# A change to a kernel

A Trainium2 kernel in raw Bass. Each change is traced through the code before it is run; then its result is given, and at the end why.

## The inputs

From the reference program:

~~~python
kernel_name = 'mk_flamingo_gated_d2_seqx_r8_e8e5f8'
~~~

The reference program's inputs, by name, type and shape:

~~~text
x: float32 [16, 64, 128]
ctx_1024: float32 [16, 64, 128]
mask_BxS2_ff1: float32 [16, 64]
g_xattn: float32 [2]
g_ffn: float32 [2]
L0_xattn_Wk: float32 [128, 128]
L0_xattn_bk: float32 [128]
L0_xattn_Wq: float32 [128, 128]
L0_xattn_bq: float32 [128]
L0_xattn_Wv: float32 [128, 128]
L0_xattn_bv: float32 [128]
L0_xattn_W1: float32 [128, 512]
L0_xattn_b1: float32 [512]
L0_xattn_W2: float32 [512, 128]
L0_xattn_b2: float32 [128]
L0_ffn_qweights: int32 [6, 128, 128]
L0_ffn_scales: float32 [6, 128, 8]
L0_ffn_biases: float32 [6, 128]
L0_ffn_lora_a: float32 [6, 32, 128]
L0_ffn_lora_b: float32 [6, 128, 32]
L0_ffn_ln_gamma: float32 [3, 128]
L0_ffn_ln_beta: float32 [3, 128]
L1_xattn_wq: float32 [128, 128]
L1_xattn_wk: float32 [128, 128]
L1_xattn_wv: float32 [128, 128]
L1_xattn_ln_gamma: float32 [128]
L1_xattn_ln_beta: float32 [128]
L1_xattn_dense_w: float32 [128, 128]
L1_xattn_dense_b: float32 [128]
L1_ffn_gate_w: float32 [8, 128]
L1_ffn_w1_stacked: float32 [8, 128, 704]
L1_ffn_w2_stacked: float32 [8, 352, 128]
~~~

## The kernel

This version passes the check below. Parts that the changes do not touch are left out, as marked.

~~~python
from contextlib import ExitStack
import concourse.bass as bass
from concourse import mybir
ALU = mybir.AluOpType
ACT = mybir.ActivationFunctionType
AX = mybir.AxisListType
F32 = mybir.dt.float32
BF16 = mybir.dt.bfloat16
I32 = mybir.dt.int32
U32 = mybir.dt.uint32
D = 128
S = 64
T = 8
HT = 4
HALF = 512
NH = 16
HD = 8
E = 8
INTER = 352
KC = [(0, 128), (128, 128), (256, 96)]
NEG = -1.0e30
R_BK, R_BQ, R_BV, R_B1, R_FB, R_FG, R_FBETA, R_LG, R_LB, R_GATE, R_MASK, R_END = 0, 1, 2, 3, 7, 13, 16, 19, 20, 21, 29, 37
KV_BANK = (5, 6, 7, 5)
def kv_batches(hf, g):
    return [8 * hf + 2 * m + g % 2 for m in (range(3), [3])[g // 2]]
def down_chain(hf):
    ffn = [(n, hf, i) for i in range(3) for n in ("y", "yT", "z")]
# ... lines 28 to 57 stand in the diff
    with ExitStack() as ctx:
        def sb(name, shape, dt=F32):
            return ctx.enter_context(nc.sbuf_tensor(name, shape, dt))
        def sem(name):
            return ctx.enter_context(nc.semaphore(name))
        ps = ctx.enter_context(nc.psum_tensor("ps", [128, 8, 512], F32))
        X = sb("X", [128, T, D])
        CX = sb("CX", [128, T, D])
        PR = sb("PR", [R_END, 128])
        PC = sb("PC", [128, R_END])
        wkqv = sb("wkqv", [128, 3, D])
        w1_sb = sb("w1_sb", [128, 4, D])
        w2_sb = sb("w2_sb", [128, 4, D])
        rows = sb("rows", [1, 8, D])
        bcast = sb("bcast", [128, 2, D])
# ... lines 73 to 78 left out
        wqkv1 = sb("wqkv1", [128, 3, D])
        dw_sb = sb("dw_sb", [128, D])
        ew1 = sb("ew1", [128, 2, 2 * INTER])
        ew2 = sb("ew2", [128, 2, 3, D])
        ident = sb("ident", [128, 128])
        identb = sb("identb", [128, 128], BF16)
        causal = sb("causal", [128, 8, S], BF16)
        hm = sb("hm", [128, NH])
        hmT = sb("hmT", [NH, 128])
        blk = sb("blk", [128, NH, HD])
        par = sb("par", [128, NH, HD])
        pairsel = sb("pairsel", [128, 4])
        neghalf = sb("neghalf", [128, HT])
        ones = sb("ones", [1, 128])
        iota8 = sb("iota8", [128, 8])
        XN = sb("XN", [128, T, D])
        XT = sb("XT", [128, 2, HALF])
# ... lines 96 to 102 stand in the diff
        mx = sb("mx", [128, 2, NH])
        sm = sb("sm", [128, 2, NH])
        rc = sb("rc", [128, 2, NH])
        rT = sb("rT", [NH, 2, 128])
        o0 = sb("o0", [128, 2, 2, S])
        o1 = sb("o1", [128, 2, 2, S])
        o2 = sb("o2", [128, 2, 2, S])
        AT = sb("AT", [128, 2, HALF])
        hE = P[0:64].rearrange("p a h s -> p (a h s)").rearrange("p (f n e) -> p f n e", f=2, e=HD)
# ... lines 112 to 117 left out
        YN = sb("YN", [128, T, D])
        gT = AT
        kp = sb("kp", [128, T, D])
        vx = sb("vx", [128, T, 132])
        kvx = sb("kvx", [128, 16, 144])
        zz = sb("zz", [128, 4, 2, NH])
        AO = CX
        kn, vn = AO, YN
        bst = sb("bst", [128, HT, 6])
        NLN = len(LN_SMALL)
# ... lines 128 to 132 left out
        topi = sb("topi", [128, T, 8], U32)
        topf = sb("topf", [128, T, 8])
        dl = sb("dl", [128, T])
        el = sb("el", [128, T])
        den = sb("den", [128, T])
        tw = sb("tw", [128, T, 2])
# ... lines 139 to 152 stand in the diff
            "params", "ctxT", "v", "x1T", "k", "q", "lbT", "weT", "k1", "v1", "kv", "scores", "probsT", "heads",
            "recT", "up", "down", "x2T", "y", "yT", "z", "x3T", "q1", "q1T", "att", "hE", "attT", "dense",
# ... lines 155 to 172 stand in the diff
                     (R_FB, 6, fbias), (R_FG, 3, ln_g), (R_FBETA, 3, ln_b), (R_LG, 1, row(lg1)),
                     (R_LB, 1, row(lb1)), (R_GATE, 8, gate_w), (R_MASK, 8, mask.rearrange("(t b) s -> t (b s)", b=2))]
# ... lines 175 to 201 stand in the diff
            sp.dma_start(gts[:, 2:4], g_ffn.partition_broadcast(128)).then_inc(ld["gates"], 16)
            def load_expert(e, slot):
                sp.dma_start(ew1[:, slot, :], w1s[e]).then_inc(ld_e[slot], 16)
                w2e = w2s[e]
                sp.dma_start(ew2[:, slot, 0:2, :], w2e[0:256, :].rearrange("(c p) d -> p c d", p=128)).then_inc(ld_e[slot], 16)
                sp.dma_start(ew2[0:96, slot, 2, :], w2e[256:352, :]).then_inc(ld_e[slot], 16)
            load_expert(0, 0)
            load_expert(1, 1)
            with sp.Fori(1, E // 2) as i:
                for slot in range(2):
                    sp.wait_ge(F["oe"], 2 * i + slot - 1)
                    load_expert(2 * i + slot, slot)
            with sp.Fori(0, E // 2) as i:
                for slot in range(2):
                    sp.wait_ge(F["oe"], 2 * i + slot + E - 1)
                    load_expert(2 * i + slot, slot)
            ov = out.rearrange("(t b) s d -> (b s) t d", b=2)
            for hf in range(2):
                sp.wait_ge(M["oe_read"], E * (hf + 1))
                sp.dma_start(ov[:, HT * hf:HT * hf + HT, :], X[:, HT * hf:HT * hf + HT, :]).then_inc(stored, 16)
            sp.wait_ge(stored, 32)
        @block.gpsimd
        def _(pool):
            g = nc.gpsimd
            n = [0]
            def link(ins):
# ... lines 228 to 270 stand in the diff
                for t in range(HT):
                    last = pe.transpose(ps[:, bank, 128 * t:128 * t + 128], src[:, t, :], ident[:])
                last.then_inc(out_sem, 1)
            def tiles(t, hf):
                return t[:, HT * hf:HT * hf + HT, :]
            def tokens_out(bank, srcT, weights, bias_row=None, extra=()):
                for t in range(HT):
# ... lines 278 to 281 left out
                    for k, (l, r) in enumerate(pairs):
                        last = pe.matmul(o, l, r, start=(k == 0), stop=(k == len(pairs) - 1))
                return last
            def params():
                pe.wait_ge(pool_step, 2)
                pe.wait_ge(ld["pr"], 16 * 11)
# ... lines 288 to 295 stand in the diff
                pe.wait_ge(M["x1T_sb"], hf + 1)
                if hf == 1:
                    pe.wait_ge(M["vm_sb"], 3)
                pe.matmul(ps[:, (1, 6)[hf], :], wkqv[:, 0, :], XT[:, hf, :], start=True, stop=True).then_inc(F["k"], 1)
                pe.matmul(ps[:, (2, 7)[hf], :], wkqv[:, 1, :], XT[:, hf, :], start=True, stop=True).then_inc(F["q"], 1)
            def ctxT(hf):
                pe.wait_ge(ld["ctx"], 16)
# ... lines 303 to 308 stand in the diff
                    src = CT[:, c // 2, (4 * (c % 2) + b) * S:(4 * (c % 2) + b) * S + S]
                    for dup in range(2):
                        last = pe.matmul(ps[64 * dup:64 * dup + 64, (5, 6, 7, 3)[c], 128 * b:128 * b + 128], src,
                                         wkqv[:, 2, :], start=True, stop=True)
                last.then_inc(F["v"], 1)
            def weights():
                pe.wait_ge(ld["q"], 64)
                pe.wait_ge(M["k_sb"], 2)
                for n in range(6):
                    last = pe.transpose(ps[0:32, 5 + n // 4, 128 * (n % 4):128 * (n % 4) + 128], lb_sb[:, n, :], ident[:])
                last.then_inc(F["lbT"], 1)
                pe.wait_ge(M["lbT_sb"], 1)
                pe.wait_ge(M["wdq_sb"], 1)
                for n in range(6):
                    o = ps[:, 5 + n // 4, 128 * (n % 4):128 * (n % 4) + 128]
                    pe.matmul(o, wdq[:, n, :], ident[:], start=True, stop=False)
                    last = pe.matmul(o, la_sb[:, n, :], lbT[:, n, :], start=False, stop=True)
                last.then_inc(F["weT"], 1)
            def k1(hf):
# ... lines 328 to 345 stand in the diff
                        pe.wait_ge(M["kvx_sb"], n - 2 if g else n)
                    for k, b in enumerate(kv_batches(hf, g)):
                        h0 = 64 * (b % 2)
                        last = pe.matmul(ps[:, KV_BANK[g], 132 * k:132 * k + 130], kp[h0:h0 + 64, b // 2, :],
                                         vx[h0:h0 + 64, b // 2, 0:130], start=True, stop=True)
                    last.then_inc(F["kv"], 1)
            def S_(t):
# ... lines 353 to 361 stand in the diff
                    pe.matmul(ps[:, hb, :], identb[:], causal[:].rearrange("p a s -> p (a s)"), start=True, stop=False)
# ... lines 363 to 371 stand in the diff
                    if n >= 2:
                        pe.wait_ge(M["probsT_sb"], n - 1)
                    else:
                        pe.wait_ge(M["vm_sb"], 4)
                    for k in range(4):
                        pr = 4 * gq + k
# ... lines 378 to 383 stand in the diff
                pe.transpose(ps[0:NH, 4, 0:128], rc[:, t % 2, :], ident[:]).then_inc(F["recT"], 1)
                pe.wait_ge(M["recT_sb"], t + 1)
                pe.matmul(ps[:, 4, 128:256], hmT[:], rT[:, t % 2, :], start=True, stop=True)
                pe.wait_ge(M["probsT_sb"], 2 * t + 2)
                for b in range(2):
                    for r in range(4):
                        last = pe.matmul(ps[32 * r:32 * r + 32, 4, 256 + 128 * b:384 + 128 * b],
                                         Vm[:, 2 * t + b, 32 * r:32 * r + 32],
                                         PT[:, t % 2, 2 * r:2 * r + 2, 64 * b:64 * b + 64], start=True, stop=True)
                last.then_inc(F["heads"], 1)
            def up(hf):
                pe.wait_ge(ld["mlp"], 32)
                pe.wait_ge(M["AT_sb"], 4 * hf + 4)
                if hf == 0:
                    pe.wait_ge(M["kvx_sb"], 8)
                for j in range(4):
                    if j == 3:
                        pe.wait_ge(M["up_sb"], 4 * hf + 1)
# ... lines 402 to 408 stand in the diff
                        pe.matmul(o, H1[:, j, 128 * t:128 * t + 128], w2_sb[:, j, :], start=(j == 0), stop=False)
                    last = pe.matmul(o, ones[:], rows[:, 0, :], start=False, stop=True)
                last.then_inc(F["down"], 1)
            def x2T(hf):
                pe.wait_ge(M["x2"], hf + 1)
                transposes(dbank(hf, 2), tiles(XN, hf), F["x2T"])
            def y(hf, i):
                pe.wait_ge(M["z_sb" if i else "x2T_sb"], nth("z", hf, i - 1) + 1 if i else hf + 1)
                tokens_out(dbank(hf, 0), hT[:, hf, :], weT[:, 2 * i, :], rows[:, 1 + i, :]).then_inc(F["y"], 1)
            def yT(hf, i):
                pe.wait_ge(M["yn"], nth("yT", hf, i) + 1)
                transposes(dbank(hf, 1), tiles(YN, hf), F["yT"])
# ... lines 421 to 429 left out
                transposes(dbank(hf, 0), tiles(XN, hf), F["x3T"])
# ... lines 431 to 435 left out
                transposes(dbank(hf, 2), tiles(YN, hf), F["q1T"])
# ... lines 437 to 460 left out
                transposes(dbank(hf, 0), tiles(XN, hf), F["x4T"])
            def gate(hf):
                pe.wait_ge(M["x4T_sb"], hf + 1)
                for t in range(HT):
                    last = pe.matmul(ps[:, dbank(hf, 1), 8 * t:8 * t + 8], XT[:, hf, 128 * t:128 * t + 128],
                                     PC[:, R_GATE:R_GATE + 8], start=True, stop=True)
                last.then_inc(F["gate"], 1)
            def chunk(c, slot, j, hf):
                k0, kn = KC[j]
# ... lines 470 to 474 left out
            def products(r, slot):
                pe.wait_ge(M["act_sb"], 3 * r + 4)
                pe.wait_ge(M["oe_read"], r)
                for t in range(HT):
                    for j, (k0, kn) in enumerate(KC):
# ... lines 480 to 486 stand in the diff
                    chunk_first()
# ... lines 488 to 493 stand in the diff
                pe.wait_ge(M["act_sb"], 3 * r + 4)
                if r > 0:
                    pe.wait_ge(M["oe_read"], r)
                for t in range(HT):
                    for j, (k0, kn) in enumerate(KC):
                        last = pe.matmul(ps[:, 7, 128 * t:128 * t + 128], am[0:kn, slot, j, 128 * t:128 * t + 128],
                                         ew2[0:kn, slot, j, :], start=(j == 0), stop=(j == 2))
                last.then_inc(F["oe"], 1)
# ... lines 502 to 505 left out
            def rounds():
                pe.wait_ge(ld_e[0], 48 * (E // 2 + 1))
                pe.wait_ge(M["x4T_sb"], 2)
                chunk(3 * E, 0, 0, 1)
                with pe.Fori(0, E // 2 - 1) as i:
                    for slot in range(2):
                        r = 2 * i + (E + slot)
                        chunk(3 * r + 1, slot, 1, 1)
                        chunk(3 * r + 2, slot, 2, 1)
                        pe.wait_ge(ld_e[1 - slot], 48 * i + 48 * (E // 2 + 1 + slot))
# ... lines 516 to 525 stand in the diff
        @block.scalar
        def _(act):
            a = nc.scalar
            def evacuate(dst, src, want, count, done):
                act.wait_ge(F[want], count)
                a.copy(dst, src).then_inc(M[done], 1)
            def ctxT(hf):
                evacuate(CT[:, hf, :], ps[:, 3 + hf, :], "ctxT", hf + 1, "ctxT_sb")
            def x1(hf):
                evacuate(XT[:, hf, :], ps[:, (0, 5)[hf], :], "x1T", hf + 1, "x1T_sb")
            def kq(hf):
                act.wait_ge(M["params_sb"], 1)
                act.wait_ge(F["k"], hf + 1)
                a.activation(kT[:, hf, :], ps[:, (1, 6)[hf], :], ACT.Identity, bias=PC[:, R_BK:R_BK + 1]).then_inc(M["k_sb"], 1)
                act.wait_ge(F["q"], hf + 1)
                a.activation(qT[:, hf, :], ps[:, (2, 7)[hf], :], ACT.Identity, bias=PC[:, R_BQ:R_BQ + 1]).then_inc(M["q_sb"], 1)
            def weights():
                for dst, src, want, done in ((lbT, ps[0:32], "lbT", "lbT_sb"), (weT, ps, "weT", "weT_sb")):
                    act.wait_ge(F[want], 1)
                    a.copy(dst[:, 0:4, :].rearrange("p n d -> p (n d)"), src[:, 5, :])
                    a.copy(dst[:, 4:6, :].rearrange("p n d -> p (n d)"), src[:, 6, 0:256]).then_inc(M[done], 1)
# ... lines 547 to 559 stand in the diff
            def up(hf):
                if hf == 1:
                    act.wait_ge(F["down"], 1)
                for j in range(4):
                    act.wait_ge(F["up"], 4 * hf + j + 1)
                    a.activation(H1[:, j, :], ps[:, dbank(hf, j % 3), :], ACT.Gelu,
                                 bias=PC[:, R_B1 + j:R_B1 + j + 1]).then_inc(M["up_sb"], 1)
            def down(hf):
                if hf == 0:
                    act.wait_ge(ld["gates"], 32)
                    a.activation(tg[:], gts[:], ACT.Tanh).then_inc(M["tanh_sb"], 1)
            def x2T(hf):
                evacuate(hT[:, hf, :], ps[:, dbank(hf, 2), :], "x2T", hf + 1, "x2T_sb")
            def yT(hf, i):
# ... lines 574 to 587 left out
            def attT(hf):
                act.wait_ge(F["attT"], hf + 1)
                for b in range(2):
                    last = a.copy(AT[:, hf, :].rearrange("c (t b h q) -> c b q t h", t=HT, b=2, h=NH)[:, b],
                                  ps[:, dbank(hf, 1), 256 * b:256 * b + 256].rearrange("c (q t h) -> c q t h", q=4, t=HT))
                last.then_inc(M["attT_sb"], 1)
            def x4T(hf):
                evacuate(XT[:, hf, :], ps[:, dbank(hf, 0), :], "x4T", hf + 1, "x4T_sb")
            def route(hf):
                act.wait_ge(M["dlog"], hf + 1)
                a.activation(el[:, HT * hf:HT * hf + HT], dl[:, HT * hf:HT * hf + HT], ACT.Exp).then_inc(M["el_sb"], 1)
            def silu(c, par_, j):
                kn = KC[j][1]
# ... lines 601 to 616 stand in the diff
        @block.vector
        def _(dve):
            v = nc.vector
            n = [0]
            ln = [0]
            def link(ins):
                n[0] += 1
                ins.then_inc(dve_step, 1)
                dve.wait_ge(dve_step, n[0])
            def stats(src):
                for t in range(HT):
                    ins = v.bn_stats(bst[:, t, :], src[:, t, :])
                link(ins)
                for t in range(HT):
                    ins = v.bn_aggr(mv[:, ln[0], t, :], bst[:, t, :])
                ins.then_inc(M["ln_var"], 1)
                ln[0] += 1
                dve.wait_ge(M["ln_var"], ln[0])
                return ln[0] - 1
            def normalize(i, src, dst):
                dve.wait_ge(M["ln_rstd"], i + 1)
                for t in range(HT):
                    ins = v.tensor_scalar(dst[:, t, :], src[:, t, :], mv[:, i, t, 0:1], rstd[:, i, t:t + 1],
                                          ALU.subtract, ALU.mult)
                return ins
            def tiles(t, hf):
                return t[:, HT * hf:HT * hf + HT, :]
            def flat(t, hf):
                return tiles(t, hf).rearrange("p t d -> p (t d)")
            def bank(b):
                return ps[:, b, :].rearrange("p (t d) -> p t d", t=HT)
            ids = {}
            def params():
# ... lines 650 to 663 stand in the diff
                dve.wait_ge(F["v"], c + 1)
                v.tensor_tensor(Vm[:, 4 * c:4 * c + 4, :], ps[:, (5, 6, 7, 3)[c], :].rearrange("p (b d) -> p b d", b=4),
                                par[:].rearrange("p h d -> p (h d)").unsqueeze(1).to_broadcast([128, 4, 128]),
                                ALU.mult).then_inc(M["vm_sb"], 1)
# ... lines 668 to 670 left out
            def weights():
                dve.wait_ge(ld["q"], 64)
                link(v.tensor_copy(wf, qw_sb[:]))
                link(v.tensor_scalar(wf, wf, 1.0 / 7.5, -1.0, ALU.mult, ALU.add))
                v.tensor_tensor(wdq[:].rearrange("p n (g k) -> p (n g) k", g=8),
# ... lines 676 to 700 stand in the diff
                    bs = kv_batches(hf, g)
                    nb = len(bs)
                    kvb = ps[:, KV_BANK[g], 0:132 * nb].rearrange("p (b d) -> p b d", b=nb)
                    v.tensor_tensor(kvx[:, bs[0]:bs[-1] + 1:2, 0:D], kvb[:, :, 0:D],
                                    blk[:].rearrange("p h d -> p (h d)").unsqueeze(1).to_broadcast([128, nb, D]), ALU.mult)
                    for b in range(nb):
                        ins = v.tensor_scalar(kvx[:, bs[b], D:D + NH], hm[:], kvb[:, b, D:D + 1], None, ALU.mult)
                    ins.then_inc(M["kvx_sb"], 1)
            def S_(t):
                sc = ps[:, 0:2, :].rearrange("p u (h s) -> p (u h) s", s=S)
                dve.wait_ge(F["scores"], t + 1)
                link(v.tensor_reduce(mx[:, t % 2, :], sc, axis=AX.X, op=ALU.max))
                if t > 1:
                    dve.wait_ge(F["probsT"], 2 * t - 2)
# ... lines 715 to 727 stand in the diff
                if t > 1:
                    dve.wait_ge(M["AT_sb"], t - 1)
                    dve.wait_ge(M["heads_sb"], t - 1)
                ob = ps[:, 4, 256:512].rearrange("p (b j q) -> p b j q", b=2, j=2)
                link(v.tensor_scalar(o0[:, s], ob[:, :, 0, :], pairsel[:, 0:1], None, ALU.mult))
                link(v.scalar_tensor_tensor(o1[:, s], ob[:, :, 1, :], pairsel[:, 1:2], o0[:, s], ALU.mult, ALU.add))
                v.tensor_tensor(o2[:, s].rearrange("p b s -> p (b s)"), o1[:, s].rearrange("p b s -> p (b s)"),
                                ps[:, 4, 128:256], ALU.mult).then_inc(M["heads_sb"], 1)
            def add_gated(g, b, hf):
                link(v.scalar_tensor_tensor(flat(X, hf), ps[:, b, :], tg[:, g:g + 1], flat(X, hf), ALU.mult, ALU.add))
            def down(hf):
                dve.wait_ge(M["tanh_sb"], 1)
                dve.wait_ge(F["down"], hf + 1)
# ... lines 741 to 818 left out
            def gated(c, slot, j, par_):
                kn = KC[j][1]
                dve.wait_ge(M["silu"], c + 1)
                v.tensor_tensor(am[0:kn, slot, j, :], ps[0:kn, PAIR[par_][1], :], sg[0:kn, par_, :], ALU.mult).then_inc(M["act_sb"], 1)
            def add_round(r, slot, hf, first=False):
                dve.wait_ge(F["oe"], r + 1)
                if not first:
                    dve.wait_ge(M["oe_read"], r)
                for t in range(HT):
# ... lines 828 to 834 stand in the diff
                if r >= 2:
# ... lines 836 to 843 stand in the diff
                    add_round(r, slot, hf)
            def rounds():
                with dve.Fori(0, E // 2) as i:
                    for slot in range(2):
                        r = 2 * i + (E + slot)
                        dve.wait_ge(F["oe"], r - 1)
                        dve.wait_ge(M["oe_read"], r)
                        v.tensor_copy(wcur[:, slot, :].unsqueeze(2), wexp[:, HT:T, bass.ds(2 * i + slot, 1)])
# ... lines 852 to 860 stand in the diff
_INS = ['x', 'ctx_1024', 'mask_BxS2_ff1', 'g_xattn', 'g_ffn', 'L0_xattn_Wk', 'L0_xattn_bk', 'L0_xattn_Wq', 'L0_xattn_bq',
        'L0_xattn_Wv', 'L0_xattn_bv', 'L0_xattn_W1', 'L0_xattn_b1', 'L0_xattn_W2', 'L0_xattn_b2', 'L0_ffn_qweights',
# ... lines 863 to 865 left out
def kernel(**inputs):
# ... lines 867 to 871 left out
    arrays, args = {}, []
    for name in _INS:
        a = _np.ascontiguousarray(inputs[name])
        arrays[f"in_{name}_dram"] = a
        args.append(nc.dram_tensor(f"in_{name}_dram", a.shape, _mybir.dt.from_np(a.dtype), kind="ExternalInput").ap())
# ... lines 877 to 880 left out
~~~

## The check

Each version is built for the chip and then run in the instruction-level simulator with its race detector on. The run must end, and the outputs must be finite and agree with the reference within bounds. A version can fail by a data race, a semaphore race, a deadlock, NaN or inf, wrong values, a read of memory that it has not written, or a refusal by the build. The simulator fills memory that was never written with NaN and refuses most reads of bytes that still belong to an earlier tile. The race detector takes semaphore waits and drains, with what follows from them, as order. Queue order serves between TensorE's matmuls and transposes, except in the row-tile case below; on another engine it does not order a compute instruction's write after an earlier compute instruction's read, whatever the distance. It also counts as data races, when nothing orders them, two engines on one PSUM bank and 32-partition quadrant, reads included; two matmuls from different row tiles of one tiling mode into one bank and quadrant; and two Pool instructions in which different Q7 cores both read or both write the same 16 partitions, the cores being counted from each operand's start partition. A wait on an engine's compute instruction covers its earlier compute instructions. Most reads of SBUF or PSUM bytes last written under another tensor's name are refused, padding included.

## Change 1, to the kernel above

~~~diff
--- before.py
+++ after.py
@@ -28,30 +28,30 @@
     return [(n, hf) for n in ("up", "down", "x2T")] + ffn + [
         (n, hf) for n in ("x3T", "q1", "q1T", "att", "hE", "attT", "dense", "X3", "x4T", "gate", "route")]
 def order():
-    out = [("params",), ("x1", 0), ("kq", 0), ("ctxT", 0), ("ctxT", 1)] + [("v", c) for c in range(4)]
-    out += [("x1", 1), ("S", 0), ("kq", 1), ("S", 1), ("T", 0), ("weights",), ("k1", 0), ("S", 2), ("T", 1),
-            ("v1", 0), ("k1", 1), ("S", 3), ("T", 2), ("v1", 1), ("kv", 0), ("S", 4), ("T", 3), ("kv", 1)]
+    out = [("x1", 0), ("params",), ("kq", 0), ("K", 0), ("x1", 1), ("ctxT", 0), ("S", 0), ("ctxT", 1)]
+    out += [("v", c) for c in range(4)]
+    out += [("K", 1), ("S", 1), ("kq", 1), ("T1", 0), ("k1", 0), ("K", 2), ("T2", 0), ("S", 2), ("k1n", 0), ("T1", 1), ("weights",),
+            ("T2", 1), ("K", 3), ("S", 3), ("v1", 0), ("T1", 2), ("k1", 1), ("v1n", 0), ("T2", 2), ("K", 4), ("S", 4), ("k1n", 1),
+            ("T1", 3), ("v1", 1), ("T2", 3), ("kv", 0), ("v1n", 1), ("K", 5), ("S", 5), ("T1", 4), ("kv", 1), ("T2", 4)]
     first, second = down_chain(0), down_chain(1)
-    for t in range(5, 9):
-        n = 1 if t < 6 else 2
-        out += ([("S", t)] if t < T else []) + first[:n] + [("T", t - 1)] + first[n:2 * n]
-        first = first[2 * n:]
-    while first:
-        out += [first.pop(0)] + ([second.pop(0)] if second else [])
-    r = 0
+    for t in range(5, 8):
+        if t < 7:
+            out += [("K", t + 1), first.pop(0), ("S", t + 1)]
+        for s in ("T1", "T2"):
+            out += [first.pop(0), first.pop(0), (s, t)]
+    while len(second) > 7:
+        out += ([first.pop(0)] if first else []) + [second.pop(0)]
+    rounds = [(s, r) for r in range(E) for s in ("Ra", "Rb")]
+    out += first
     while second:
-        out += [second.pop(0)]
-        if r < E and (len(second) % 2 or len(second) < 3):
-            out += [("R", r)]
-            r += 1
-    out += [("R", k) for k in range(r, E)] + [("rounds",)]
-    return out
+        out += [second.pop(0), rounds.pop(0)]
+    return out + rounds + [("rounds",)]
 ORDER = order()
 def nth(name, hf, i):
     return [s for s in ORDER if s[0] == name].index((name, hf, i))
 PAIR = ((0, 1), (5, 6))
-LN_SMALL = [s[0] in ("k1", "v1", "q1", "dense") for s in ORDER
-            if s[0] in ("x1", "k1", "v1", "down", "y", "q1", "dense", "X3") or (s[0] == "z" and s[2] == 2)]
+LN_STEPS = [s for s in ORDER if s[0] in ("x1", "k1", "v1", "down", "y", "q1", "dense", "X3") or (s[0] == "z" and s[2] == 2)]
+LN_SMALL = [s[0] in ("k1", "v1", "q1", "dense") for s in LN_STEPS]
 def flamingo(nc, x, ctx_in, mask, g_xattn, g_ffn, Wk, bk, Wq, bq, Wv, bv, W1, b1, W2, b2,
              qw, scales, fbias, lora_a, lora_b, ln_g, ln_b, wq1, wk1, wv1, lg1, lb1,
              dense_w, dense_b, gate_w, w1s, w2s, out):
@@ -96,7 +96,7 @@
         CT = sb("CT", [128, 2, HALF])
         kT = sb("kT", [128, 2, HALF])
         qT = sb("qT", [128, 2, HALF])
-        Km = sb("Km", [128, NH, 2 * HALF])
+        Km = sb("Km", [128, 2, NH, 128])
         Vm = sb("Vm", [128, 16, D])
         P = sb("P", [128, 2, NH, S])
         PT = sb("PT", [128, 2, 8, 128])
@@ -139,14 +139,15 @@
         oh = sb("oh", [128, T, 2, 8])
         wexp = sb("wexp", [128, T, 8])
         wcur = sb("wcur", [128, 2, HT])
-        sg = Km[:, 0:2, 0:HALF]
-        am = Km[:, 2:8, 0:HALF].rearrange("p (a j) n -> p a j n", a=2)
-        names = ["x", "ctx", "pr", "wkqv", "mlp", "rows", "gates", "q", "l1"]
+        sg = sb("sg", [128, 2, HALF])
+        am = sb("am", [128, 2, 3, HALF])
+        names = ["bcast", "ctx", "pr", "wkqv", "mlp", "rows", "gates", "q", "l1"]
         ld = {n: sem("ld_" + n) for n in names}
-        kmask = [sem("keys_placed_0"), sem("keys_placed_1")]
+        ld_x = [sem("ld_x_0"), sem("ld_x_1")]
         ld_e = [sem("ld_expert_even"), sem("ld_expert_odd")]
         stored = sem("stored")
         consts = sem("consts_ready")
+        hm_ready = sem("head_mask_ready")
         pool_step = sem("pool_step")
         dve_step = sem("dve_step")
         F = {n: sem("pe_" + n) for n in [
@@ -155,18 +156,29 @@
             "x4T", "gate", "h", "oe"]}
         M = {n: sem(n) for n in [
             "params_sb", "ctxT_sb", "vm_sb", "x1", "x1T_sb", "k_sb", "q_sb", "wdq_sb", "lbT_sb", "weT_sb",
-            "k1_read", "v1_read", "kp_sb", "vx_sb", "kvx_sb", "centered", "exped", "sums", "probsT_sb", "recT_sb",
+            "kp_sb", "vx_sb", "kvx_sb", "centered", "exped", "sums", "probsT_sb", "recT_sb",
             "heads_sb", "AT_sb", "up_sb", "x2", "x2T_sb", "yn", "gT_sb", "z_sb", "x3",
             "x3T_sb", "q1_read", "q1T_sb", "relu_sb", "att_sb", "hE_sb", "attT_sb", "dense_read", "x4", "x4T_sb",
             "gate_read", "dlog", "el_sb", "silu", "act_sb", "oe_read", "tanh_sb",
-            "ln_var", "ln_rstd", "km_zero"]}
+            "ln_var", "ln_rstd", "keys_lo", "keys_hi", "kn", "vn"]}
         block = ctx.enter_context(nc.Block())
         def dbank(hf, k):
             return ((5, 6, 7), (2, 3, 4))[hf][k]
+        def place_keys(eng, calls, t, part):
+            hf, hs = t // HT, slice(8 * part, 8 * part + 8)
+            eng.wait_ge(M["k_sb"], hf + 1)
+            if t > 1:
+                eng.wait_ge(F["scores"], t - 1)
+            calls.tensor_tensor(Km[:, t % 2, hs, :],
+                                kT[:, hf, 128 * (t % HT):128 * (t % HT) + 128].unsqueeze(1).to_broadcast([128, 8, 128]),
+                                hm[:, hs].unsqueeze(2).to_broadcast([128, 8, 128]),
+                                ALU.mult).then_inc(M[("keys_lo", "keys_hi")[part]], 1)
         @block.sync
         def _(sp):
-            sp.dma_start(X[:], x.rearrange("(t b) s d -> (b s) t d", b=2)).then_inc(ld["x"], 16)
+            xv = x.rearrange("(t b) s d -> (b s) t d", b=2)
             row = lambda a: a.rearrange("(a d) -> a d", d=128)
+            for hf in range(2):
+                sp.dma_start(X[:, HT * hf:HT * hf + HT, :], xv[:, HT * hf:HT * hf + HT, :]).then_inc(ld_x[hf], 16)
             for i, w in enumerate((Wk, Wq, Wv)):
                 sp.dma_start(wkqv[:, i, :], w).then_inc(ld["wkqv"], 16)
             stack = [(R_BK, 1, row(bk)), (R_BQ, 1, row(bq)), (R_BV, 1, row(bv)), (R_B1, 4, row(b1)),
@@ -175,27 +187,19 @@
             for r, n, src in stack:
                 sp.dma_start(PR[r:r + n, :], src).then_inc(ld["pr"], 16)
             sp.dma_start(CX[:], ctx_in.rearrange("(t b) s d -> (b s) t d", b=2)).then_inc(ld["ctx"], 16)
-            def place_keys(hf):
-                sp.wait_ge(M["km_zero"], 1)
-                sp.wait_ge(M["k_sb"], hf + 1)
-                for h in range(NH):
-                    sp.dma_start(Km[HD * h:HD * h + HD, h, HALF * hf:HALF * hf + HALF],
-                                 kT[HD * h:HD * h + HD, hf, :]).then_inc(kmask[hf], 16)
-            place_keys(0)
+            for i, w in enumerate((wq1, wk1, wv1)):
+                sp.dma_start(wqkv1[:, i, :], w).then_inc(ld["l1"], 16)
+            sp.dma_start(dw_sb[:], dense_w).then_inc(ld["l1"], 16)
+            sp.dma_start(bcast[:, 0, :], lg1.partition_broadcast(128)).then_inc(ld["bcast"], 16)
+            sp.dma_start(bcast[:, 1, :], lb1.partition_broadcast(128)).then_inc(ld["bcast"], 16)
             sp.dma_start(qw_sb[:], qw.rearrange("n o d -> o n d")).then_inc(ld["q"], 16)
             sp.dma_start(sc_sb[:], scales.rearrange("n o g -> o n g")).then_inc(ld["q"], 16)
             sp.dma_start(la_sb[:], lora_a.rearrange("n r d -> r n d")).then_inc(ld["q"], 16)
             sp.dma_start(lb_sb[:], lora_b.rearrange("n o r -> o n r")).then_inc(ld["q"], 16)
-            for i, w in enumerate((wq1, wk1, wv1)):
-                sp.dma_start(wqkv1[:, i, :], w).then_inc(ld["l1"], 16)
-            sp.dma_start(dw_sb[:], dense_w).then_inc(ld["l1"], 16)
             sp.dma_start(rows[:, 0, :], row(b2)).then_inc(ld["rows"], 16)
             for j, n in enumerate((0, 2, 4, 5)):
                 sp.dma_start(rows[:, 1 + j, :], fbias[n:n + 1, :]).then_inc(ld["rows"], 16)
             sp.dma_start(rows[:, 5, :], row(dense_b)).then_inc(ld["rows"], 16)
-            sp.dma_start(bcast[:, 0, :], lg1.partition_broadcast(128)).then_inc(ld["rows"], 16)
-            sp.dma_start(bcast[:, 1, :], lb1.partition_broadcast(128)).then_inc(ld["rows"], 16)
-            place_keys(1)
             sp.dma_start(w1_sb[:].rearrange("p c d -> p (c d)"), W1).then_inc(ld["mlp"], 16)
             sp.dma_start(w2_sb[:], W2.rearrange("(c p) d -> p c d", p=128)).then_inc(ld["mlp"], 16)
             sp.dma_start(gts[:, 0:2], g_xattn.partition_broadcast(128)).then_inc(ld["gates"], 16)
@@ -228,43 +232,74 @@
                 n[0] += 1
                 ins.then_inc(pool_step, 1)
                 pool.wait_ge(pool_step, n[0])
-            def rstd_of(i):
+            def rstd_of(*step):
+                i = LN_STEPS.index(step)
                 pool.wait_ge(M["ln_var"], i + 1)
                 link(g.tensor_scalar(ve[:, i, :], mv[:, i, :, 1], 1e-6 if LN_SMALL[i] else 1e-5, 1.0, ALU.add, ALU.mult))
                 g.tensor_tensor(rstd[:, i, :], ve[:, i, :], neghalf[:], ALU.pow).then_inc(M["ln_rstd"], 1)
-            g.memset(neghalf[:], -0.5)
-            g.memset(causal[:], 0.0)
-            g.memset(ones[:], 1.0)
+            g.memset(ident[:], 0.0)
             g.memset(hm[:], 1.0)
-            g.memset(hmT[:], 1.0)
-            g.memset(par[:], 1.0)
-            g.memset(ident[:], 0.0)
-            link(g.memset(identb[:], 0.0))
+            link(g.memset(neghalf[:], -0.5))
             link(g.affine_select(out=ident[:], in_=ident[:], compare_op=ALU.not_equal, fill=1.0, base=0,
                                  pattern=[[-1, 128]], channel_multiplier=1))
-            rstd_of(0)
-            g.affine_select(out=identb[:], in_=identb[:], compare_op=ALU.not_equal, fill=1.0, base=0,
-                            pattern=[[-1, 128]], channel_multiplier=1)
-            pv = par[:].rearrange("p (g two) d -> p g two d", two=2)
-            link(g.memset(pv[0:64, :, 1, :], 0.0))
             link(g.affine_select(out=hm[:], in_=hm[:], compare_op=ALU.is_ge, fill=0.0, base=0,
                                  pattern=[[-HD, NH]], channel_multiplier=1))
-            link(g.memset(pv[64:128, :, 0, :], 0.0))
             link(g.affine_select(out=hm[:], in_=hm[:], compare_op=ALU.is_ge, fill=0.0, base=HD - 1,
                                  pattern=[[HD, NH]], channel_multiplier=-1))
-            link(g.affine_select(out=hmT[:], in_=hmT[:], compare_op=ALU.is_ge, fill=0.0, base=0,
-                                 pattern=[[1, 128]], channel_multiplier=-HD))
-            link(g.affine_select(out=hmT[:], in_=hmT[:], compare_op=ALU.is_ge, fill=0.0, base=HD - 1,
-                                 pattern=[[-1, 128]], channel_multiplier=HD))
-            for b in range(2):
-                c = causal[64 * b:64 * b + 64, :, :]
-                link(g.affine_select(out=c, in_=c, compare_op=ALU.is_gt, fill=NEG, base=0,
-                                     pattern=[[0, 8], [-1, S]], channel_multiplier=1))
-                link(g.memset(causal[64 * b:64 * b + 1, :, 0:1], 0.0))
-            g.iota(iota8[:], [[1, 8]], base=0, channel_multiplier=0, allow_small_or_imprecise_dtypes=True)
-            g.memset(vx[:], 1.0).then_inc(consts, 1)
-            for i in range(1, NLN):
-                rstd_of(i)
+            g.engine_nop().then_inc(hm_ready, 1)
+            def x1(hf):
+                rstd_of("x1", hf)
+                if hf == 0:
+                    g.memset(causal[:], 0.0)
+                    g.memset(ones[:], 1.0)
+                    g.memset(hmT[:], 1.0)
+                    g.memset(par[:], 1.0)
+                    g.memset(vx[:], 1.0)
+                    link(g.memset(identb[:], 0.0))
+                    g.affine_select(out=identb[:], in_=identb[:], compare_op=ALU.not_equal, fill=1.0, base=0,
+                                    pattern=[[-1, 128]], channel_multiplier=1)
+                    pv = par[:].rearrange("p (g two) d -> p g two d", two=2)
+                    link(g.memset(pv[0:64, :, 1, :], 0.0))
+                    link(g.memset(pv[64:128, :, 0, :], 0.0))
+                    link(g.affine_select(out=hmT[:], in_=hmT[:], compare_op=ALU.is_ge, fill=0.0, base=0,
+                                         pattern=[[1, 128]], channel_multiplier=-HD))
+                    link(g.affine_select(out=hmT[:], in_=hmT[:], compare_op=ALU.is_ge, fill=0.0, base=HD - 1,
+                                         pattern=[[-1, 128]], channel_multiplier=HD))
+                    for b in range(2):
+                        c = causal[64 * b:64 * b + 64, :, :]
+                        link(g.affine_select(out=c, in_=c, compare_op=ALU.is_gt, fill=NEG, base=0,
+                                             pattern=[[0, 8], [-1, S]], channel_multiplier=1))
+                        link(g.memset(causal[64 * b:64 * b + 1, :, 0:1], 0.0))
+                    g.iota(iota8[:], [[1, 8]], base=0, channel_multiplier=0,
+                           allow_small_or_imprecise_dtypes=True).then_inc(consts, 1)
+            def K(t):
+                place_keys(pool, g, t, 1)
+            def ctx_side(src, name, hf):
+                def b_(c):
+                    return bcast[:, c, :].unsqueeze(1).to_broadcast([128, HT, D])
+                tl = src[:, HT * hf:HT * hf + HT, :]
+                if name == "kn":
+                    pool.wait_ge(ld["bcast"], 32)
+                pool.wait_ge(M[name], hf + 1)
+                link(g.tensor_tensor(tl, tl, b_(0), ALU.mult))
+                link(g.tensor_tensor(tl, tl, b_(1), ALU.add))
+                if name == "kn":
+                    link(g.tensor_scalar(tl, tl, 0.0, 1e-6, ALU.max, ALU.add))
+                for t in range(HT * hf, HT * hf + HT):
+                    ins = g.tensor_scalar(kp[:, t, :] if name == "kn" else vx[:, t, 0:D], src[:, t, :],
+                                          PC[:, R_MASK + t:R_MASK + t + 1], None, ALU.mult)
+                ins.then_inc(M["kp_sb" if name == "kn" else "vx_sb"], 1)
+            for name, *args in ORDER:
+                if name == "x1":
+                    x1(*args)
+                elif name == "K":
+                    K(*args)
+                elif name == "k1n":
+                    ctx_side(kn, "kn", *args)
+                elif name == "v1n":
+                    ctx_side(vn, "vn", *args)
+                elif (name, *args) in LN_STEPS:
+                    rstd_of(name, *args)
         @block.tensor
         def _(pe):
             def transposes(bank, src, out_sem):
@@ -288,8 +323,6 @@
                 pe.transpose(ps[:, 7, 0:R_END], PR[:, :], ident[0:R_END, 0:R_END]).then_inc(F["params"], 1)
             def x1(hf):
                 pe.wait_ge(M["x1"], hf + 1)
-                if hf == 1:
-                    pe.wait_ge(M["vm_sb"], 1)
                 transposes((0, 5)[hf], tiles(XN, hf), F["x1T"])
             def kq(hf):
                 pe.wait_ge(ld["wkqv"], 48)
@@ -303,6 +336,8 @@
                 transposes(3 + hf, tiles(CX, hf), F["ctxT"])
             def values(c):
                 pe.wait_ge(M["ctxT_sb"], c // 2 + 1)
+                if c == 0:
+                    pe.wait_ge(M["x1T_sb"], 2)
                 if c == 2:
                     pe.wait_ge(M["params_sb"], 1)
                 for b in range(4):
@@ -328,18 +363,18 @@
                 pe.wait_ge(ld["l1"], 64)
                 pe.wait_ge(M["q_sb"], 2)
                 if hf == 1:
-                    pe.wait_ge(M["k1_read"], 1)
+                    pe.wait_ge(M["kn"], 1)
                 tokens_out(7, CT[:, hf, :], wqkv1[:, 1, :]).then_inc(F["k1"], 1)
             def v1(hf):
                 pe.wait_ge(M["weT_sb"], 1)
                 if hf == 1:
-                    pe.wait_ge(M["v1_read"], 1)
+                    pe.wait_ge(M["vn"], 1)
                 tokens_out(5, CT[:, hf, :], wqkv1[:, 2, :]).then_inc(F["v1"], 1)
             def kv(hf):
                 pe.wait_ge(M["kp_sb"], hf + 1)
                 pe.wait_ge(M["vx_sb"], hf + 1)
-                pe.wait_ge(M["v1_read"], 2)
-                pe.wait_ge(M["k1_read"], 2)
+                pe.wait_ge(M["vn"], 2)
+                pe.wait_ge(M["kn"], 2)
                 for g in range(4):
                     n = 4 * hf + g
                     if n >= 3:
@@ -353,9 +388,9 @@
                 hf = t // HT
                 if t == 0:
                     pe.wait_ge(consts, 1)
-                if t % HT == 0:
-                    pe.wait_ge(kmask[hf], 16 * NH)
-                    pe.wait_ge(M["q_sb"], hf + 1)
+                pe.wait_ge(M["q_sb"], hf + 1)
+                pe.wait_ge(M["keys_lo"], t + 1)
+                pe.wait_ge(M["keys_hi"], t + 1)
                 if t > 0:
                     pe.wait_ge(M["centered"], t)
                 for hb in range(2):
@@ -363,9 +398,9 @@
                     for b in range(2):
                         tok = t * 128 + 64 * b
                         last = pe.matmul(ps[64 * b:64 * b + 64, hb, :], qT[:, hf, tok % HALF:tok % HALF + S],
-                                         Km[:, 8 * hb:8 * hb + 8, tok:tok + S], start=False, stop=True)
+                                         Km[:, t % 2, 8 * hb:8 * hb + 8, S * b:S * b + S], start=False, stop=True)
                 last.then_inc(F["scores"], 1)
-            def T_(t):
+            def T1(t):
                 pe.wait_ge(M["exped"], t + 1)
                 for gq in range(2):
                     n = 2 * t + gq
@@ -378,6 +413,7 @@
                         last = pe.transpose(ps[:, 2 + gq, 128 * k:128 * k + 128],
                                             P[:, t % 2, 2 * pr:2 * pr + 2, :].rearrange("p a s -> p (a s)"), ident[:])
                     last.then_inc(F["probsT"], 1)
+            def T2(t):
                 pe.wait_ge(M["sums"], t + 1)
                 if t > 0:
                     pe.wait_ge(M["heads_sb"], t)
@@ -402,7 +438,7 @@
                     pe.matmul(ps[:, dbank(hf, j % 3), :], w1_sb[:, j, :], AT[:, hf, :], start=True, stop=True).then_inc(F["up"], 1)
             def down(hf):
                 pe.wait_ge(M["up_sb"], 4 * hf + 4)
-                pe.wait_ge(ld["rows"], 16 * 8)
+                pe.wait_ge(ld["rows"], 16 * 6)
                 for t in range(HT):
                     o = ps[:, dbank(hf, 1), 128 * t:128 * t + 128]
                     for j in range(4):
@@ -480,7 +516,7 @@
                         last = pe.matmul(ps[:, 7, 128 * t:128 * t + 128], am[0:kn, slot, j, 128 * t:128 * t + 128],
                                          ew2[0:kn, slot, j, :], start=(j == 0), stop=(j == 2))
                 last.then_inc(F["oe"], 1)
-            def R(r):
+            def Ra(r):
                 if r == 0:
                     pe.wait_ge(M["gate_read"], 1)
                     pe.wait_ge(ld_e[0], 48)
@@ -488,6 +524,8 @@
                 hf, slot = r // E, r % 2
                 chunk(3 * r + 1, slot, 1, hf)
                 chunk(3 * r + 2, slot, 2, hf)
+            def Rb(r):
+                hf, slot = r // E, r % 2
                 if r % E < E - 1:
                     pe.wait_ge(ld_e[1 - slot], 48 * ((r + 1) // 2 + 1))
                     chunk(3 * r + 3, 1 - slot, 0, hf)
@@ -516,10 +554,11 @@
                         chunk(3 * r + 3, 1 - slot, 0, 1)
                         products(r, slot)
                 for r in (2 * E - 2, 2 * E - 1):
-                    R(r)
-            STEPS = dict(params=params, x1=x1, kq=kq, ctxT=ctxT, v=values, S=S_, T=T_, weights=weights, k1=k1, v1=v1, kv=kv,
+                    Ra(r)
+                    Rb(r)
+            STEPS = dict(params=params, x1=x1, kq=kq, ctxT=ctxT, v=values, S=S_, T1=T1, T2=T2, weights=weights, k1=k1, v1=v1, kv=kv,
                          up=up, down=down, x2T=x2T, y=y, yT=yT, z=z, x3T=x3T, q1=q1, q1T=q1T, att=att, hE=hE_,
-                         attT=attT, dense=dense, x4T=x4T, gate=gate, R=R, rounds=rounds)
+                         attT=attT, dense=dense, x4T=x4T, gate=gate, Ra=Ra, Rb=Rb, rounds=rounds)
             for name, *args in ORDER:
                 if name in STEPS:
                     STEPS[name](*args)
@@ -547,13 +586,14 @@
             def S_(t):
                 act.wait_ge(M["centered"], t + 1)
                 a.activation(P[:, t % 2], P[:, t % 2], ACT.Exp).then_inc(M["exped"], 1)
-            def T_(t):
+            def T1(t):
                 for gq in range(2):
                     n = 2 * t + gq
                     if t > 1:
                         act.wait_ge(F["heads"], t - 1)
                     evacuate(PT[:, t % 2, 4 * gq:4 * gq + 4, :].rearrange("p n q -> p (n q)"), ps[:, 2 + gq, :],
                              "probsT", n + 1, "probsT_sb")
+            def T2(t):
                 act.wait_ge(M["heads_sb"], t + 1)
                 a.activation(AT[:, t // HT, 128 * (t % HT):128 * (t % HT) + 128], o2[:, t % 2].rearrange("p b s -> p (b s)"),
                              ACT.Identity, bias=PC[:, R_BV:R_BV + 1]).then_inc(M["AT_sb"], 1)
@@ -601,16 +641,18 @@
                 act.wait_ge(F["h"], c + 1)
                 act.wait_ge(M["act_sb"], c)
                 a.activation(sg[0:kn, par_, :], ps[0:kn, PAIR[par_][0], :], ACT.Silu).then_inc(M["silu"], 1)
-            def R(r):
-                for j in range(3):
+            def Ra(r):
+                for j in range(2):
                     silu(3 * r + j, (3 * r + j) % 2, j)
+            def Rb(r):
+                silu(3 * r + 2, r % 2, 2)
             def rounds():
                 with act.Fori(0, E // 2) as i:
                     for slot in range(2):
                         for j in range(3):
                             silu(6 * i + (3 * E + 3 * slot + j), (3 * slot + j) % 2, j)
-            STEPS = dict(ctxT=ctxT, x1=x1, kq=kq, weights=weights, S=S_, T=T_, up=up, down=down, x2T=x2T, yT=yT, x3T=x3T,
-                         q1T=q1T, hE=hE_, attT=attT, x4T=x4T, route=route, R=R, rounds=rounds)
+            STEPS = dict(ctxT=ctxT, x1=x1, kq=kq, weights=weights, S=S_, T1=T1, T2=T2, up=up, down=down, x2T=x2T, yT=yT, x3T=x3T,
+                         q1T=q1T, hE=hE_, attT=attT, x4T=x4T, route=route, Ra=Ra, Rb=Rb, rounds=rounds)
             for name, *args in ORDER:
                 if name in STEPS:
                     STEPS[name](*args)
@@ -650,14 +692,13 @@
                 dve.wait_ge(F["params"], 1)
                 v.tensor_copy(PC[:], ps[:, 7, 0:R_END]).then_inc(M["params_sb"], 1)
             def x1(hf):
-                if hf == 0:
-                    dve.wait_ge(ld["x"], 16)
+                dve.wait_ge(ld_x[hf], 16)
                 i = stats(tiles(X, hf))
                 normalize(i, tiles(X, hf), tiles(XN, hf)).then_inc(M["x1"], 1)
-                if hf == 0:
-                    for h in range(NH):
-                        last = v.memset(Km[:, h, :], 0.0)
-                    last.then_inc(M["km_zero"], 1)
+            def K(t):
+                if t == 0:
+                    dve.wait_ge(hm_ready, 1)
+                place_keys(dve, v, t, 0)
             def values(c):
                 if c == 0:
                     dve.wait_ge(consts, 1)
@@ -676,25 +717,16 @@
                                 wf.rearrange("p n (g k) -> p (n g) k", g=8),
                                 sc_sb[:].rearrange("p n g -> p (n g)").unsqueeze(2).to_broadcast([128, 48, 16]),
                                 ALU.mult).then_inc(M["wdq_sb"], 1)
-            def ctx_side(src, bk_, name, hf):
-                dve.wait_ge(ld["rows"], 16 * 8)
-                dve.wait_ge(F[name], hf + 1)
-                i = stats(bank(bk_))
-                normalize(i, bank(bk_), tiles(src, hf)).then_inc(M[name + "_read"], 1)
-                dve.wait_ge(M[name + "_read"], hf + 1)
-                for c, op in ((0, ALU.mult), (1, ALU.add)):
-                    link(v.tensor_tensor(tiles(src, hf), tiles(src, hf), bcast[:, c, :].unsqueeze(1).to_broadcast([128, HT, D]), op))
-                if src is kn:
-                    link(v.tensor_scalar(tiles(src, hf), tiles(src, hf), 0.0, 1e-6, ALU.max, ALU.add))
-                for t in range(HT):
-                    g = HT * hf + t
-                    ins = v.tensor_scalar(kp[:, g, :] if src is kn else vx[:, g, 0:D], src[:, g, :],
-                                          PC[:, R_MASK + g:R_MASK + g + 1], None, ALU.mult)
-                ins.then_inc(M["kp_sb" if src is kn else "vx_sb"], 1)
             def k1(hf):
-                ctx_side(kn, 7, "k1", hf)
+                dve.wait_ge(F["k1"], hf + 1)
+                ids["k", hf] = stats(bank(7))
+            def k1n(hf):
+                normalize(ids["k", hf], bank(7), tiles(kn, hf)).then_inc(M["kn"], 1)
             def v1(hf):
-                ctx_side(vn, 5, "v1", hf)
+                dve.wait_ge(F["v1"], hf + 1)
+                ids["v", hf] = stats(bank(5))
+            def v1n(hf):
+                normalize(ids["v", hf], bank(5), tiles(vn, hf)).then_inc(M["vn"], 1)
             def kv(hf):
                 for g in range(4):
                     dve.wait_ge(F["kv"], 4 * hf + g + 1)
@@ -715,13 +747,15 @@
                     dve.wait_ge(M["sums"], t - 1)
                 v.tensor_tensor(P[:, t % 2], sc, mx[:, t % 2, :].unsqueeze(2).to_broadcast([128, NH, S]),
                                 ALU.subtract).then_inc(M["centered"], 1)
-            def T_(t):
+            def T1(t):
                 s = t % 2
                 dve.wait_ge(M["exped"], t + 1)
                 link(v.tensor_reduce(sm[:, s, :], P[:, s], axis=AX.X, op=ALU.add))
                 if t > 1:
                     dve.wait_ge(F["recT"], t - 1)
                 v.reciprocal(rc[:, s, :], sm[:, s, :]).then_inc(M["sums"], 1)
+            def T2(t):
+                s = t % 2
                 dve.wait_ge(F["recT"], t + 1)
                 v.tensor_copy(rT[:, s, :], ps[0:NH, 4, 0:128]).then_inc(M["recT_sb"], 1)
                 dve.wait_ge(F["heads"], t + 1)
@@ -828,7 +862,7 @@
                     ins = v.scalar_tensor_tensor(X[:, HT * hf + t, :], ps[:, 7, 128 * t:128 * t + 128],
                                                  wcur[:, slot, t:t + 1], X[:, HT * hf + t, :], ALU.mult, ALU.add)
                 ins.then_inc(M["oe_read"], 1)
-            def R(r):
+            def Ra(r):
                 hf, slot = r // E, r % 2
                 if r == 0:
                     v.engine_nop().then_inc(M["act_sb"], 1)
@@ -836,8 +870,11 @@
                     dve.wait_ge(F["oe"], r - 1)
                     dve.wait_ge(M["oe_read"], r - 1)
                 v.tensor_copy(wcur[:, slot, :], wexp[:, HT * hf:HT * hf + HT, r % E])
-                for j in range(3):
+                for j in range(2):
                     gated(3 * r + j, slot, j, (3 * r + j) % 2)
+            def Rb(r):
+                hf, slot = r // E, r % 2
+                gated(3 * r + 2, slot, 2, r % 2)
                 if r % E > 0:
                     add_round(r - 1, 1 - slot, hf, r == 1)
                 if r % E == E - 1 and hf == 0:
@@ -852,9 +889,9 @@
                         for j in range(3):
                             gated(3 * r + j, slot, j, (3 * slot + j) % 2)
                         add_round(r, slot, 1)
-            STEPS = dict(params=params, x1=x1, v=values, weights=weights, k1=k1, v1=v1, kv=kv, S=S_, T=T_, down=down, x2T=x2T,
+            STEPS = dict(params=params, x1=x1, v=values, weights=weights, k1=k1, v1=v1, k1n=k1n, v1n=v1n, kv=kv, S=S_, K=K, T1=T1, T2=T2, down=down, x2T=x2T,
                          y=y, yT=yT, z=z, x3T=x3T, q1=q1, q1T=q1T, att=att, dense=dense, X3=X3, x4T=x4T, gate=gate,
-                         route=route, R=R, rounds=rounds)
+                         route=route, Ra=Ra, Rb=Rb, rounds=rounds)
             for name, *args in ORDER:
                 if name in STEPS:
                     STEPS[name](*args)
~~~

### Trace

1. Hunks, in order.
- `order()`: new ORDER with K, T1/T2, k1n/v1n, Ra/Rb; `params` now follows `("x1",0)`; `LN_STEPS` added.
- `Km` shrinks to `[128,2,NH,128]`, slot `t % 2`.
- `sg`, `am` become their own tensors; `ld["x"]` becomes `ld_x[0..1]`; new `ld["bcast"]`, `hm_ready`, `keys_lo`, `keys_hi`, `kn`, `vn`; `km_zero`, `kmask`, `k1_read`, `v1_read` go.
- `place_keys`: writes `Km` from `kT` and `hm`, heads 0-7 on DVE, heads 8-15 on Pool.
- SP: X in two DMAs; key DMAs removed; `bcast` on its own semaphore.
- Pool: constants split; `hm_ready`; `x1`, `K`, `ctx_side`, `rstd_of` driven by ORDER.
- PE: `x1(1)` loses the `vm_sb` wait; `values(0)` waits `x1T_sb>=2`; k1/v1/kv wait `kn`/`vn`; `S_` waits on keys; T split; `rows` count 16*6; R split.
- ACT: T and R split.
- DVE: `ld_x`, `K`, k1/k1n, v1/v1n, T split, R split.

2. DMA counts. `rows`: b2, four fbias rows and dense_b make 6 DMAs, matching `16 * 6`. `bcast`: 2 DMAs, wait 32. `l1`: 4 DMAs, wait 64. Each `ld_x` takes one DMA. Space falls: `Km` goes from 64 KiB to 16 KiB, while `sg` and `am` add 4 and 12 KiB.

3. Pool start. The first link is on `g.memset(neghalf[:], -0.5)`, the second on the `ident` select, so `pe.wait_ge(pool_step, 2)` still covers `ident`. PE `x1(0)` now precedes `params()` and reads `ident`. Is it ordered? PE waits `M["x1"]>=1`, DVE `normalize` waited `ln_rstd>=1`, and Pool raised that after link 2. The chain closes it. `hm_ready` rides an `engine_nop` after a linked select.

4. Pool neighbours without a link. The check counts two Pool instructions in which different Q7 cores read or write the same 16 partitions, with cores counted from each operand's start partition.
- The unlinked `identb` select is followed by a memset of `par`, a different tensor whose operand also starts at partition 0, and that memset is linked.
- `causal[64:128]` select and memset are each linked; `iota` follows.
- In `ctx_side`, all operands start at partition 0.
- Pool `K(t)` and `rstd_of` touch different tensors, and all their operands start at partition 0. Nothing found.

5. `Km` double buffer. `K(t)` writes slot `t%2` after `F["scores"]>=t-1`: t=2 waits 1, so `S(0)` has finished with slot 0; t=7 waits 6, so `S(5)` has finished with slot 1. `S(t)` waits `keys_lo`, `keys_hi >= t+1`. Both halves are written before every read, so the lost zero memset is not needed. `K(4)` waits `k_sb>=2`, and `("kq",1)` is earlier in ORDER. Pool's read of `hm` follows its own links. DVE and Pool write disjoint heads.

6. Early deadlock question. PE `S(0)` waits `consts`. Pool raises it in `x1(0)`, which needs only `ln_var>=1`. Pool `K(0)` needs `k_sb>=1`: ACT `kq(0)` needs `params_sb` and `F["k"]`, both earlier in ORDER. DVE `x1(1)` needs `ln_rstd>=2`, from Pool after `K(0)`. No cycle.

7. Early banks.
- Bank 0: `x1T(0)` is read by ACT before `kq(0)`; `S(0)` waits `q_sb>=1`, which covers that read and the bank 1 read.
- Bank 5: `x1(1)` has no earlier user. `values(0)` overwrites it after `x1T_sb>=2`.
- Bank 7: `values(2)` waits `params_sb`.
- Bank 3: `values(3)` waits `ctxT_sb>=2`.
- Banks 6, 7 in `kq(1)`: `vm_sb>=3`.
- Banks 2, 3 in `T1(0)`: `vm_sb>=4`; `q_sb>=1` was already waited.
- Bank 4 in `T2(0)`: `ctxT_sb>=2` was waited in `values(2)`.

8. Bank 7 through the middle, in PE order: `kq(1)`, `k1(0)`, `k1(1)`, `kv(0)`. `k1(0)` waits `q_sb>=2`; `k1(1)` waits `kn>=1`; `kv` waits `kn>=2`. `weights` now comes after `k1(0)`, but `5 + n // 4` reaches only banks 5 and 6, and `k_sb>=2` guards bank 6. Bank 5: `v1(0)` waits `weT_sb`; `v1(1)` waits `vn>=1`; `kv(0)` waits `vn>=2`.

9. Does `kv(0)` wait on something later? ORDER has `("kv",0), ("v1n",1)`. PE `kv(0)` runs `pe.wait_ge(M["vn"], 2)` before its matmuls. `M["vn"]` is raised only by DVE `v1n`: `normalize(ids["v", hf], bank(5), tiles(vn, hf)).then_inc(M["vn"], 1)`. DVE's STEPS holds both `kv` and `v1n`, and its program is emitted in ORDER, so its sequence here is `v1n(0)`, `T2(2)`, `K(4)`, `S(4)`, `k1n(1)`, `T1(3)`, `v1(1)`, `T2(3)`, `kv(0)`, `v1n(1)`. On reaching `kv(0)`, `vn` is 1. DVE `kv(0)` begins with `dve.wait_ge(F["kv"], 4 * hf + g + 1)`, which is `F["kv"]>=1`. `F["kv"]` is raised only by PE `kv`, after its wait for `vn>=2`. The Trainium skill, page "PSUM — Partial Sum Buffer", states that the VectorE queue is strict FIFO, so `v1n(1)` cannot pass the wait in front of it. PE waits on DVE and DVE waits on PE. In the passing version `v1(1)` held the whole normalize and came before `kv(0)`, so the count of 2 was reached there.

10. Can something fail before that point? Layer-norm indices: DVE `stats` order is x1(0), x1(1), k1(0), v1(0), k1(1), v1(1), and `LN_STEPS` gives Pool the same order, so `ln_rstd` counts agree.
- `bst` reuse: each `stats` ends with a wait on `ln_var`.
- `kn` is `CX`: `k1n(0)` writes it after `F["k1"]`, which follows PE's `ctxT` transposes.
- Pool's read of `PC`: `k_sb` follows ACT's wait on `params_sb`.
- `vx` memset: it precedes links before `ctx_side` writes.

11. Pool progress up to the cycle. `k1n(0)` on Pool waits `kn>=1`; DVE `k1n(0)` needs `ln_rstd>=3`, raised at Pool's `k1(0)` step, earlier. `K(2)` waits `scores>=1`, met by `S(0)`. `v1n(0)` and `k1n(1)` follow the same pattern. `rstd_of("v1",1)` needs `ln_var>=6`, from DVE `v1(1)`, which is reached. Pool then stops at `v1n(1)` on `vn>=2` as well.

12. T split. PE `T1(t)` for n>=2 waits `probsT_sb>=n-1`. ACT `T1(t)` waits `heads>=t-1`, from `T2(t-2)`, earlier. DVE `S(2)` waits `probsT>=2` and `sums>=1`, both from `T1(0)`. For `P` slot 0, ACT's earlier Exp is covered through `exped`. DVE `T2(2)` waits `AT_sb>=1`, from ACT `T2(0)`. All of these close.

13. Later parts, briefly. `Rb` parity `r % 2` equals `(3r+2) % 2`. The tail zips 7 remaining `second` steps with 16 round steps. The bodies of `chunk`, `chunk_first` and several down-chain steps are left out, so they are not judged; they lie beyond the cycle.

14. Weighing. Every access checked before `("kv",0)` is ordered by a printed wait or chain. The cycle in step 9, PE on `vn>=2` against DVE on `F["kv"]>=1`, rests only on printed lines and holds on every schedule. The forecast is a deadlock at `kv(0)`.

Verdict before the run: it deadlocks (chance of passing: 2 in 100).

### Result

The version deadlocked.

~~~text
DeadlockException: Deadlock detected!
simulate(): machine quiescent with 24 timeline(s) still parked — deadlock:
  core 0 I-1517: parked on SemWait { wait: SyncWait { sync_type: semaphore, id: 163, ant_name: Some("centered"), wait_mode: sem_ge_imm, wait_value: Some(6), wait_reg: None }, receive_overhead_ns: 8 }
  core 0 I-1938: parked on SemWait { wait: SyncWait { sync_type: semaphore, id: 128, ant_name: Some("pe_kv"), wait_mode: sem_ge_imm, wait_value: Some(1), wait_reg: None }, receive_overhead_ns: 7 }
  core 0 I-2651: parked on SemWait { wait: SyncWait { sync_type: semaphore, id: 149, ant_name: Some("pe_oe"), wait_mode: sem_ge_reg, wait_value: None, wait_reg: Some("SP_tmp_102") }, receive_overhead_ns: 0 }
[cut]
~~~

## Trying a fix

Step 9 found it: `I-1938`, on `pe_kv` for 1, is DVE `kv(0)`, ahead of its own `v1n(1)`; ACT `S(5)` waits `centered` 6. PE's wait is cut. Bank 5 is still unread, so order must change, not the `vn` count.

~~~diff
--- before.py
+++ after.py
@@ -33,5 +33,5 @@
     out += [("K", 1), ("S", 1), ("kq", 1), ("T1", 0), ("k1", 0), ("K", 2), ("T2", 0), ("S", 2), ("k1n", 0), ("T1", 1), ("weights",),
             ("T2", 1), ("K", 3), ("S", 3), ("v1", 0), ("T1", 2), ("k1", 1), ("v1n", 0), ("T2", 2), ("K", 4), ("S", 4), ("k1n", 1),
-            ("T1", 3), ("v1", 1), ("T2", 3), ("kv", 0), ("v1n", 1), ("K", 5), ("S", 5), ("T1", 4), ("kv", 1), ("T2", 4)]
+            ("T1", 3), ("v1", 1), ("T2", 3), ("v1n", 1), ("kv", 0), ("K", 5), ("S", 5), ("T1", 4), ("kv", 1), ("T2", 4)]
     first, second = down_chain(0), down_chain(1)
     for t in range(5, 8):
~~~

DVE now raises `vn` to 2 before it waits for `F["kv"]`; its normalize needs `ln_rstd` 6, which Pool raises at the earlier `v1(1)` step. Pool's order and the layer-norm indices are unchanged. No count or space total moves. The risk is a second fault in the down chain or the `Ra`/`Rb` tail, which the deadlock hid and whose bodies are partly left out; the printed waits there close. Chance of passing: 77 in 100.

The patched version passed the check.

The run confirms that the swap cures the cycle and that no later fault shows in the simulator; it was not run on a chip. No wait is added, and `T2(3)` still stands between `v1(1)` and `v1n(1)`, so the split is kept and no overlap that could have run is given up. The cause's "Bank 5 is still unread" is false: `stats(bank(5))` has read it, and only the normalize's read is outstanding.

## Why change 1 failed

The rule comes from the code and from the Trainium skill, "PSUM — Partial Sum Buffer": the VectorE queue is strict FIFO, so an increment that stands behind a wait cannot be delivered to whatever must end that wait. Before the change the normalize of both halves stood inside the `v1` steps, ahead of `("kv", 0)`. The waits are unsatisfiable on any schedule, so a chip would hang too (not run).

The trace in hindsight. The forecast of a deadlock was right, and step 9 decided it; the patched version swaps exactly the pair named there. The counts hold on recount: 6 `rows` DMAs, `Km` from 64 to 16 KiB, `ln_var >= 6` for `v1(1)`, 7 `second` steps against 16 round steps. Step 13 left `chunk`, `chunk_first` and several down-chain bodies unjudged because they are left out; the patched version passes the check, which settles that doubt for the simulator.

To carry over. When a step is split in two and all engines emit their programs from one shared order list, take each wait count and find the step that delivers the last needed increment. On the incrementing engine, that step must come before any wait that can end only after the waiting engine has passed its own wait, whether directly or through a third engine. A wait for something that the waiting engine delivers earlier may stand in front of it.
